# A change to a kernel

A Trainium2 kernel in raw Bass. Each change is traced through the code before it is run; then its result is given, and at the end why.

## The inputs

The reference program's inputs, by name, type and shape:

~~~text
x: float32 [16, 112, 256]
ctx_1024: float32 [16, 375, 256]
mask_1x1xSxS2_if1: int32 [1, 1, 112, 375]
mask_BxS2_bf1: bool [16, 375]
L0_attn_Wqkv: float32 [256, 768]
L0_attn_bqkv: float32 [768]
L0_attn_Wproj: float32 [256, 256]
L0_attn_bproj: float32 [256]
L0_attn_gamma: float32 []
L0_xattn_W_q: float32 [256, 256]
L0_xattn_W_k: float32 [256, 256]
L0_xattn_W_v: float32 [256, 256]
L0_xattn_W_o: float32 [256, 256]
L0_ffn_gate_w: float32 [256, 8]
L0_ffn_gate_b: float32 [8]
L0_ffn_w1: float32 [8, 256, 1024]
L0_ffn_b1: float32 [8, 1024]
L0_ffn_w2: float32 [8, 1024, 256]
L0_ffn_b2: float32 [8, 256]
L0_ffn_ws1: float32 [256, 1024]
L0_ffn_bs1: float32 [1024]
L0_ffn_ws2: float32 [1024, 256]
L0_ffn_bs2: float32 [256]
L1_attn_Wq: float32 [256, 256]
L1_attn_bq: float32 [256]
L1_attn_Wk: float32 [256, 256]
L1_attn_bk: float32 [256]
L1_attn_Wv: float32 [256, 256]
L1_attn_bv: float32 [256]
L1_attn_Wo: float32 [256, 256]
L1_attn_bo: float32 [256]
L1_attn_J_attn: float32 [16, 16, 16]
L1_attn_lambda_attn: float32 []
L1_xattn_W_q: float32 [256, 256]
L1_xattn_b_q: float32 [256]
L1_xattn_W_kv: float32 [256, 512]
L1_xattn_b_kv: float32 [512]
L1_xattn_W_o: float32 [256, 256]
L1_xattn_b_o: float32 [256]
L1_ffn_q_w: float32 [1024, 256]
L1_ffn_k_w: float32 [1024, 256]
L1_ffn_v_w: float32 [64, 256, 128]
L1_ffn_o_w: float32 [64, 128, 256]
L1_ffn_sel_v_w: float32 [64, 256]
L1_ffn_sel_o_w: float32 [64, 256]
L1_ffn_route_scale: float32 [1]
~~~

## The kernel

This version passes the check below. Parts that the changes do not touch are left out, as marked.

~~~python
from contextlib import ExitStack
import concourse.bass as bass
from concourse import mybir
F32 = mybir.dt.float32
F32R = mybir.dt.float32r
U8 = mybir.dt.uint8
I32 = mybir.dt.int32
ALU = mybir.AluOpType
ACT = mybir.ActivationFunctionType
AX = mybir.AxisListType
B, T, D = 16, 112, 256
TOK = B * T
P = 128
DC = D // P
S2 = 375
KT, KP = 3, 125
CB = 4
NC = B // CB
CT = CB * T
H, HD = 16, 16
EPS = 1e-5
NEG = 4.0e9
ds = bass.ds
# ... lines 24 to 34 left out
    def sb(self, name, shape, dt=F32):
        return self.stack.enter_context(self.nc.sbuf_tensor(f"{self.name}_{name}", shape, dt))
# ... lines 37 to 40 left out
    def sem(self, name):
        self.sems.append(self.nc.alloc_semaphore(f"{self.name}_{name}"))
        return self.sems[-1]
    def block(self):
        return self.stack.enter_context(self.nc.Block())
class Chain:
    def __init__(self, engine, sem, base=0):
        self.engine, self.sem, self.base, self.n = engine, sem, base, 0
    def link(self, instruction, passed=None):
        self.n += 1
        instruction.then_inc(self.sem, 1)
        if passed is None:
            self.engine.wait_ge(self.sem, self.base + self.n)
        else:
            wait_apart(self.engine, passed, (self.sem, self.base + self.n))
def wait(engine, sem, count):
    if not isinstance(count, int) or count > 0:
        engine.wait_ge(sem, count)
def wait_apart(engine, passed, *waits):
    for sem, count in waits:
        wait(engine, sem, count)
    if not all(isinstance(count, int) for sem, count in waits):
# ... lines 63 to 67 left out
def rows(ap, n):
    return ap.rearrange("(a n) -> a n", a=1).broadcast_to([n, ap.shape[0]])
def column(ap, m):
    return ap[m * P:(m + 1) * P].rearrange("(p a) -> p a", a=1)
def stage_load(nc, x_in, x, xt, ident):
    with Stage(nc, "load") as s:
        ps = s.banks("ps", 4)
        loaded, ident_zero, ident_ready = s.sem("loaded"), s.sem("ident_zero"), s.sem("ident_ready")
        transposed, xt_ready = s.sem("transposed"), s.sem("xt_ready")
        block = s.block()
        @block.sync
        def _(sp):
            sp.dma_start(x[:], x_in.rearrange("b t d -> t b d")).then_inc(loaded, 16)
        @block.gpsimd
        def _(pool):
            pool.memset(ident[:], 0.0).then_inc(ident_zero, 1)
            pool.wait_ge(ident_zero, 1)
            pool.affine_select(out=ident[:], in_=ident[:], compare_op=ALU.not_equal, fill=1.0, base=0,
                               pattern=[[-1, P]], channel_multiplier=1).then_inc(ident_ready, 1)
        @block.tensor
        def _(pe):
            pe.wait_ge(loaded, 16)
            pe.wait_ge(ident_ready, 1)
            for c in range(NC):
                for d in range(DC):
                    n = c * DC + d
                    if n >= 4:
                        pe.wait_ge(xt_ready, n - 3)
                    for j in range(CB):
                        last = nc.tensor.transpose(ps[:, n % 4, j * T:(j + 1) * T],
                                                   x[:, c * CB + j, d * P:(d + 1) * P], ident[0:T, 0:T])
                    last.then_inc(transposed, 1)
        @block.scalar
        def _(act):
            for n in range(NC * DC):
                c, d = n // DC, n % DC
                act.wait_ge(transposed, n + 1)
                nc.scalar.copy(xt[:, d, c * CT:(c + 1) * CT], ps[:, n % 4, 0:CT]).then_inc(xt_ready, 1)
def stage_decay_attention(nc, x, xt, ident, Wqkv, bqkv, Wproj, bproj, gamma):
    with Stage(nc, "decay") as s:
# ... lines 108 to 133 left out
        ps = s.banks("ps", 8)
# ... lines 135 to 137 left out
        xs_ready, qk_done, v_done, qk_ready = (s.sem(n) for n in ("xs_ready", "qk_done", "v_done", "qk_ready"))
        chain = s.sem("chain")
        s_done, shifted, exped, normed = s.sem("s_done"), s.sem("shifted"), s.sem("exped"), s.sem("normed")
# ... lines 141 to 143 left out
        block = s.block()
        CHAIN = 12
        @block.sync
        def _(sp):
            sp.dma_start(w[:], Wqkv.rearrange("(c p) n -> p c n", p=P)).then_inc(w_loaded, 16)
            sp.dma_start(wp[:], Wproj.rearrange("(c p) n -> p c n", p=P)).then_inc(w_loaded, 16)
            for m in range(4):
                sp.dma_start(qk_bias[:, m:m + 1], column(bqkv, m)).then_inc(w_loaded, 16)
            sp.dma_start(v_bias[:], rows(bqkv[2 * D:3 * D], T)).then_inc(w_loaded, 16)
            sp.dma_start(y_bias[:], rows(bproj, T)).then_inc(w_loaded, 16)
            sp.dma_start(gam[:], rows(gamma, T)).then_inc(gam_loaded, 16)
        @block.gpsimd
        def _(pool):
            c = Chain(pool, pool_chain)
            pool.memset(half[:], -0.5).then_inc(half_ready, 1)
            c.link(pool.iota(power[:], pattern=[[-1, T]], base=0, channel_multiplier=1,
                             allow_small_or_imprecise_dtypes=True))
# ... lines 161 to 163 left out
            pool.affine_select(out=mask[:], in_=mask[:], compare_op=ALU.is_ge, fill=0.0, base=0,
                               pattern=[[-1, T]], channel_multiplier=1).then_inc(mask_ready, 1)
# ... lines 166 to 274 left out
def stage_cross_attention(nc, name, x, xt, ident, ctx, weights, transposed, biases, mask, mask_by_batch):
    with Stage(nc, name) as s:
# ... lines 277 to 313 left out
        ps = s.banks("ps", 8)
# ... lines 315 to 324 left out
        s_done, s_max, exped, t_done = (s.sem(n) for n in ("s_done", "s_max", "exped", "t_done"))
# ... lines 326 to 328 left out
        xn_ready, xt_done, xt_ready, chain = (s.sem(n) for n in ("xn_ready", "xt_done", "xt_ready", "chain"))
# ... lines 330 to 333 left out
        block = s.block()
# ... lines 335 to 445 left out
        def _(pe):
# ... lines 447 to 498 left out
            def values(b, parity, h):
                wait_turned_read(pe, b, h)
                if h == 0:
                    wait(pe, o_read, b)
                r = h % 4 * 32
                for t in range(KT):
                    last = nc.tensor.matmul(ps[r:r + 32, OUT, h // 4 * T:(h // 4 + 1) * T], vv[parity][:, t, h, :],
                                            pt[:, h % NB, t * T:(t + 1) * T], start=t == 0, stop=t == KT - 1)
                last.then_inc(pv_done, 1)
# ... lines 508 to 557 left out
        def _(act):
# ... lines 559 to 580 left out
            def exponent(b, parity, h):
                act.wait_ge(s_max, b * H + h + 1)
                wait(act, t_done, b * H + h - NB + 1)
                nc.scalar.activation(pr[:, h % NB, :], sc[:, h % NB, :], ACT.Exp, bias=mn[parity][:, h:h + 1],
                                     scale=-1.0, accum_out=rs[parity][:, h:h + 1]).then_inc(exped, 1)
# ... lines 586 to 589 left out
            def tail(b, part):
# ... lines 591 to 597 left out
                else:
                    act.wait_ge(xt_done, b + 1)
                    nc.scalar.copy(xt[:, :, ds(b * T, T)], ps[:, TAIL, 0:DC * T].rearrange("p (a b) -> p a b", a=DC))\
                        .then_inc(xt_ready, 1)
            TAIL_AT = {5: 0, 9: 1, 15: 2}
            FRONT_AT = {0: 0, 1: 1, 4: 2, 5: 3, 7: 4}
            def batch(b, parity, first, last):
# ... lines 605 to 616 stand in the diff
                        tail(b - 1, TAIL_AT[i])
            for u in range(ACT_UNITS):
                front(0, 0, u)
# ... lines 620 to 626 left out
        def _(dve):
            pre = Chain(dve, chain)
# ... lines 629 to 661 left out
            def maximum(b, parity, h):
                wait_apart(dve, dve_passed, (s_done, b * H + h + 1), (exped, b * H + h - NB + 1))
                mask_of = masked[parity if mask_by_batch else 0]
                nc.vector.tensor_tensor_reduce(out=sc[:, h % NB, :], in0=ps[0:T, SCORES + h % 2, 0:S2], in1=mask_of[:],
                                               scale=-0.25, scalar=3e38, op0=ALU.add, op1=ALU.min,
# ... lines 667 to 716 left out
def stage_coupled_attention(nc, x, xt, ident, weights, biases, J, lam):
    with Stage(nc, "coupled") as s:
# ... lines 719 to 721 left out
        HP = P // HD
# ... lines 723 to 756 left out
        ps = s.banks("ps", 8)
# ... lines 758 to 761 left out
        xs_ready, qk_done, v_done, j_done = (s.sem(n) for n in ("xs_ready", "qk_done", "v_done", "j_done"))
        qk_ready, tanh_ready, v_ready, qj_ready, k_ready = (s.sem(n) for n in ("qk_ready", "tanh_ready", "v_ready", "qj_ready", "k_ready"))
        s_done, shifted, exped, summed, t_done, pt_ready, pv_done = (
            s.sem(n) for n in ("s_done", "shifted", "exped", "summed", "t_done", "pt_ready", "pv_done"))
        o_read, t1_done, otok_ready, t2_done = (s.sem(n) for n in ("o_read", "t1_done", "otok_ready", "t2_done"))
        o_ready, y_done, var_ready, rstd_ready = (s.sem(n) for n in ("o_ready", "y_done", "var_ready", "rstd_ready"))
        xn_ready, xt_done, xt_ready, chain = (s.sem(n) for n in ("xn_ready", "xt_done", "xt_ready", "chain"))
        CHAIN = G + 5
        LOADS = 11 + H
        block = s.block()
# ... lines 772 to 792 left out
        def _(pool):
# ... lines 794 to 800 left out
            c.link(pool.affine_select(out=head_mask[:], in_=head_mask[:], compare_op=ALU.is_ge, fill=0.0, base=0,
                                      pattern=[[-HD, HP]], channel_multiplier=1))
            pool.affine_select(out=head_mask[:], in_=head_mask[:], compare_op=ALU.is_ge, fill=0.0, base=HD - 1,
                               pattern=[[HD, HP]], channel_multiplier=-1).then_inc(const_ready, 1)
# ... lines 805 to 815 left out
        def _(pe):
# ... lines 817 to 864 left out
            def values(b, parity, g):
                pe.wait_ge(pt_ready, b * G + g + 1)
                if g == 0:
                    wait(pe, o_read, b)
                    pe.wait_ge(v_ready, b + 1)
                for j in range(GH):
                    last = nc.tensor.matmul(ps[j * 32:j * 32 + 32, OUT, g * T:(g + 1) * T], vv[parity][:, g * GH + j, :],
                                            pt[:, g % NB, j, :], start=True, stop=True)
                last.then_inc(pv_done, 1)
# ... lines 874 to 898 left out
            def steps(b, parity, first, last):
# ... lines 900 to 923 left out
        def _(act):
# ... lines 925 to 928 left out
            def front(b, parity, u):
# ... lines 930 to 946 left out
                else:
                    act.wait_ge(j_done, b + 1)
                    nc.scalar.activation(qj[parity][:].rearrange("p a b -> p (a b)"), bank0[:, 0:DC * T], ACT.Identity,
                                         scale=lam4[:]).then_inc(qj_ready, 1)
            bank0 = ps[:, FRONT, :]
            def exponent(b, g):
                act.wait_ge(shifted, b * G + g + 1)
                wait(act, t_done, b * G + g - NB + 1)
                wait(act, summed, b * G + g - NB + 1)
                nc.scalar.activation(pr[:, g % NB], sc[:, g % NB], ACT.Exp, scale=0.25).then_inc(exped, 1)
# ... lines 957 to 996 left out
        def _(dve):
# ... lines 998 to 1022 left out
            def tail(b, parity, part, ch):
                if part == 0:
                    dve.wait_ge(summed, b * G + G)
                    ch.link(nc.vector.reciprocal(ri[:], rs[parity][:]))
                    dve.wait_ge(t1_done, b + 1)
                    nc.vector.tensor_tensor(otok[:], ps[0:T, TAIL, :].rearrange("p (h e) -> p h e", e=32)[:, :, 0:HD],
                                            ri[:].unsqueeze(2).broadcast_to([T, H, HD]), ALU.mult).then_inc(otok_ready, 1)
# ... lines 1030 to 1036 left out
                else:
                    dve.wait_ge(rstd_ready, b + 1)
                    wait(dve, x_stored, b)
                    nc.vector.tensor_scalar(xn[:], y[:], mv[:, 0:1], rstd[:], ALU.subtract, ALU.mult).then_inc(xn_ready, 1)
# ... lines 1041 to 1060 left out
            ch = Chain(dve, chain, B * CHAIN - 5)
            for part in range(3):
                tail(B - 1, 1, part, ch)
def split_tokens(nc, s, act, dve, xt, xh, xl, high_ready, low_ready):
    for c in range(NC):
        cols = slice(c * CT, (c + 1) * CT)
        if act is not None:
            nc.scalar.copy(xh[:, :, cols], xt[:, :, cols]).then_inc(high_ready, 1)
        if dve is not None:
            dve.wait_ge(high_ready, c + 1)
            nc.vector.tensor_sub(xl[:, :, cols], xt[:, :, cols], xh[:, :, cols].bitcast(F32)).then_inc(low_ready, 1)
def top_two(nc, chain, ramp, values, best, second, sel1, sel2, work, groups, E):
    def wide(v):
# ... lines 1074 to 1086 stand in the diff
        gb = s.sb("gb", [T, E])
        b2_all = s.sb("b2_all", [E + 1, D])
        ramp = s.sb("ramp", [T, E])
        logits = s.sb("logits", [T, B, E])
        best, second, work, share, rest = (s.sb(n, [T, B]) for n in ("best", "second", "work", "share", "rest"))
        sel1, sel2 = (s.sb(n, [T, B, E]) for n in ("sel1", "sel2"))
        comb = s.sb("comb", [T, B, E + 1])
        ps = s.banks("ps", 8)
        loaded, ramp_ready, logits_done, chain_sem = (s.sem(n) for n in ("loaded", "ramp_ready", "logits_done", "chain"))
        gap_ready, exped, comb_ready, turned, comb_t_ready, bias_done, acc_ready = (
            s.sem(n) for n in ("gap_ready", "exped", "comb_ready", "turned", "comb_t_ready", "bias_done", "acc_ready"))
        block = s.block()
        @block.sync
        def _(sp):
            sp.dma_start(gw[:], gate_w.rearrange("(c p) e -> p c e", p=P)).then_inc(loaded, 16)
            sp.dma_start(gb[:], rows(gate_b, T)).then_inc(loaded, 16)
            sp.dma_start(b2_all[0:E, :], b2).then_inc(loaded, 16)
            sp.dma_start(b2_all[E:E + 1, :], bs2.rearrange("(a n) -> a n", a=1)).then_inc(loaded, 16)
        @block.gpsimd
        def _(pool):
            pool.iota(ramp[:], pattern=[[-1, E]], base=E, channel_multiplier=0,
                      allow_small_or_imprecise_dtypes=True)
            pool.memset(comb[:], 1.0).then_inc(ramp_ready, 1)
        @block.tensor
        def _(pe):
            pe.wait_ge(loaded, 64)
# ... lines 1113 to 1116 left out
            last.then_inc(logits_done, 1)
# ... lines 1118 to 1131 left out
        def _(act):
            act.wait_ge(gap_ready, 1)
            nc.scalar.activation(share[:], work[:], ACT.Exp).then_inc(exped, 1)
            for c in range(NC):
                act.wait_ge(turned, c + 1)
                nc.scalar.copy(comb_t[:, c * CT:(c + 1) * CT], ps[0:E + 1, 1 + c, 0:CT]).then_inc(comb_t_ready, 1)
        @block.vector
        def _(dve):
            c = Chain(dve, chain_sem)
            dve.wait_ge(ramp_ready, 1)
            dve.wait_ge(loaded, 64)
# ... lines 1143 to 1149 stand in the diff
            c.link(nc.vector.reciprocal(rest[:], rest[:]))
            c.link(nc.vector.tensor_mul(share[:], share[:], rest[:]))
            c.link(nc.vector.tensor_tensor(sel1[:], sel1[:], rest[:].unsqueeze(2).broadcast_to([T, B, E]), ALU.mult))
            c.link(nc.vector.tensor_tensor(sel2[:], sel2[:], share[:].unsqueeze(2).broadcast_to([T, B, E]), ALU.mult))
            nc.vector.tensor_add(comb[:, :, 0:E], sel1[:], sel2[:]).then_inc(comb_ready, 1)
            for n in range(NC * DC):
                dve.wait_ge(bias_done, n + 1)
                cols = slice(n // DC * CT, (n // DC + 1) * CT)
                nc.vector.tensor_add(acc[:, n % DC, cols], ps[:, 5 + n % 2, 0:CT], xt[:, n % DC, cols]).then_inc(acc_ready, 1)
def stage_moe(nc, x, xt, ident, w1, b1, w2, ws1, bs1, ws2, comb_t, acc, E, HID):
    HT = HID // P
    with Stage(nc, "moe") as s:
        xh, xl = (s.sb(n, [P, DC, TOK], F32R) for n in ("xh", "xl"))
# ... lines 1163 to 1171 left out
        gate = s.sb("gate", [P, 2, CT])
# ... lines 1173 to 1175 left out
        ps = s.banks("ps", 8)
# ... lines 1177 to 1179 left out
        x_high, x_low, up_done, gelu_done, chain, h_ready, down_done = (
            s.sem(n) for n in ("x_high", "x_low", "up_done", "gelu_done", "chain", "h_ready", "down_done"))
# ... lines 1182 to 1184 left out
        block = s.block()
# ... lines 1186 to 1198 left out
        def _(sp):
            sp.dma_start(w1_raw[:], ws1.rearrange("(c p) n -> p c n", p=P)).then_inc(w_loaded, 16)
            sp.dma_start(w2_raw[:], ws2.rearrange("(m p) n -> p m n", p=P)).then_inc(w_loaded, 16)
            sp.dma_start(b1_rows[0:E * HT, :], b1.rearrange("e (m p) -> (e m) p", p=P)).then_inc(b_loaded, 16)
            sp.dma_start(b1_rows[E * HT:(E + 1) * HT, :], bs1.rearrange("(m p) -> m p", p=P)).then_inc(b_loaded, 16)
            with sp.Fori(0, E) as e:
                sp.wait_ge(w_low, e * PIECES + PIECES)
                sp.dma_start(w1_raw[:].unsqueeze(1), w1[ds(e, 1)].rearrange("a (c p) n -> p a c n", p=P)).then_inc(w_loaded, 16)
                sp.dma_start(w2_raw[:].unsqueeze(1), w2[ds(e, 1)].rearrange("a (m p) n -> p a m n", p=P)).then_inc(w_loaded, 16)
        @block.gpsimd
        def _(pool):
            pool.memset(ones[:], 1.0).then_inc(ones_ready, 1)
# ... lines 1211 to 1326 left out
def stage_moe_norm(nc, x, xt, ident, acc):
    with Stage(nc, "moenorm") as s:
# ... lines 1329 to 1333 left out
        ps = s.banks("ps", 8)
        turned, chain, half_ready, var_ready, rstd_ready, x_ready, xt_done, xt_ready = (
            s.sem(n) for n in ("turned", "chain", "half_ready", "var_ready", "rstd_ready", "x_ready", "xt_done", "xt_ready"))
        block = s.block()
# ... lines 1338 to 1340 left out
        def _(pool):
            pool.memset(half[:], -0.5).then_inc(half_ready, 1)
            pool.wait_ge(half_ready, 1)
            for c in range(NC):
                pool.wait_ge(var_ready, c + 1)
                pool.tensor_tensor(rstd[:, c * CB:(c + 1) * CB], var[:, c * CB:(c + 1) * CB],
                                   half[:, c * CB:(c + 1) * CB], ALU.pow).then_inc(rstd_ready, 1)
# ... lines 1348 to 1362 left out
        def _(act):
            for c in range(NC):
                for k in range(DC):
                    act.wait_ge(xt_done, c * DC + k + 1)
                    nc.scalar.copy(xt[:, k, c * CT:(c + 1) * CT], ps[:, 2 * c + k, 0:CT]).then_inc(xt_ready, 1)
        @block.vector
        def _(dve):
# ... lines 1370 to 1382 left out
            def scale(c):
                dve.wait_ge(rstd_ready, c + 1)
                for b in range(c * CB, c * CB + CB):
                    last = nc.vector.tensor_scalar(x[:, b, :], token_major(b), mv[:, b, 0:1], rstd[:, b:b + 1],
                                                   ALU.subtract, ALU.mult)
                last.then_inc(x_ready, 1)
            for c in range(NC):
                statistics(c)
# ... lines 1391 to 1422 stand in the diff
            pe.wait_ge(sel_ready, 1)
            for b in range(B):
                for k in range(DC):
                    last = nc.tensor.matmul(ps[0:T, b // CB, b % CB * P:(b % CB + 1) * P], xt[:, k, b * T:(b + 1) * T],
                                            sel[:, k, :], start=k == 0, stop=k == DC - 1)
                if b % CB == CB - 1:
                    last.then_inc(logits_done, 1)
        @block.scalar
# ... lines 1431 to 1463 stand in the diff
        vw = [[s.sb(f"vw{b}{i}", [P, DC, E * PW], F32R) for i in range(2)] for b in range(2)]
        ow = [[s.sb(f"ow{b}{i}", [P, E, D], F32R) for i in range(2)] for b in range(2)]
        qkw = [s.sb(f"qkw{i}", [P, DC, 2 * P], F32R) for i in range(2)]
        qk = s.sb("qk", [P, 2, TOK])
# ... lines 1468 to 1474 stand in the diff
        pr = s.sb("pr", [T, CB, T])
        pt = s.sb("pt", [T, CB, T])
        rs = s.sb("rs", [T, CB])
# ... lines 1478 to 1489 stand in the diff
            head(0, 0, True, False)
            with engine.Fori(0, (HS - 2) // 2) as i:
                head(i * 2 + 1, 1, False, False)
                head(i * 2 + 2, 0, False, False)
            head(HS - 1, 1, False, True)
            drain()
        def chunk_of(h, b):
            c, step = b // CB - 1, b % CB
            return h * NC + c, c % NC, step
        def v_pieces(parity):
            return [(v_raw[:, k].rearrange("p e d -> p (e d)"), vw[parity][0][:, k, :], vw[parity][1][:, k, :])
                    for k in range(DC)]
# ... lines 1502 to 1507 stand in the diff
            def load_v(h):
                for k in range(DC):
                    sp.dma_start(v_raw[:, k], v_w[ds(h * E, E), k * P:(k + 1) * P, :].rearrange("e p d -> p e d"))\
                        .then_inc(v_loaded, 16)
            def load_qk(h):
                sp.dma_start(qk_raw[:, 0, :], q_w[ds(h * PW, PW)]).then_inc(qk_loaded, 16)
# ... lines 1514 to 1519 stand in the diff
            with sp.Fori(1, HS) as h:
                sp.wait_ge(vw_low, h * DC)
                load_v(h)
                sp.wait_ge(qkw_turned, h)
# ... lines 1524 to 1532 stand in the diff
                for k in range(DC):
                    for n in range(2):
                        last = nc.tensor.transpose(ps[:, QUERIES, k * 2 * P + n * P:k * 2 * P + (n + 1) * P],
                                                   qk_raw[:, n, k * P:(k + 1) * P], ident[:])
                last.then_inc(qkw_turned, 1)
            def queries(h, c):
                pe.wait_ge(qkw_low, h + 1)
                for n in range(2):
                    wait(pe, qk_ready, (h * NC + c) * 2 + n - 1)
                    for k in range(DC):
                        last = split_product(nc, ps[:, QUERIES + n, 0:CT], [a[:, k, n * P:(n + 1) * P] for a in qkw],
                                             [a[:, k, c * CT:(c + 1) * CT] for a in (xh, xl)], k == 0, k == DC - 1)
                    last.then_inc(qk_done, 1)
            def values(h, parity, b):
                slot = h * B + b
                if b == 0:
                    pe.wait_ge(vw_low, h * DC + DC)
                for n in range(2):
                    wait(pe, (v_dve, v_act)[n], slot)
                    for k in range(DC):
                        last = split_product(nc, ps[0:T, VALUES + n, :], [a[:, k, b * T:(b + 1) * T] for a in (xh, xl)],
                                             [a[:, k, n * EH * PW:(n + 1) * EH * PW] for a in vw[parity]],
                                             k == 0, k == DC - 1)
                    last.then_inc(values_done, 1)
            def outputs(h, parity, b):
# ... lines 1558 to 1560 left out
                if b == 0:
                    pe.wait_ge(ow_low, h * 2 + 2)
# ... lines 1563 to 1567 left out
            def attend(chunk, c, step):
                if step == 0:
                    pe.wait_ge(qk_ready, chunk * 2 + 2)
                    wait(pe, shifted, chunk)
# ... lines 1572 to 1575 left out
                    last.then_inc(s_done, 1)
                elif step == 1:
                    pe.wait_ge(exped, chunk + 1)
                    wait(pe, ct_low, chunk)
# ... lines 1580 to 1582 left out
                elif step == 2:
                    pe.wait_ge(pt_ready, chunk + 1)
                    pe.wait_ge(v_ready, (chunk + 1) * CB)
# ... lines 1586 to 1589 left out
            def head(h, parity, first, last):
                for b in range(B):
                    if not first or b >= CB:
                        attend(*chunk_of(h, b))
# ... lines 1594 to 1597 left out
                    values(h, parity, b)
                    if not first:
                        outputs(h - 1, 1 - parity, b)
            def drain():
                for b in range(B):
                    if b < CB:
                        attend(*chunk_of(HS, b))
                    outputs(HS - 1, 1, b)
            turn_weights(0)
# ... lines 1607 to 1613 stand in the diff
            def weights_turned(h):
                act.wait_ge(qkw_turned, h + 1)
                nc.scalar.copy(qkw[0][:].rearrange("p a b -> p (a b)"), ps[:, QUERIES, :]).then_inc(qkw_high, 1)
            def queries(h, c):
# ... lines 1618 to 1632 stand in the diff
                    act.wait_ge(shifted, chunk + 1)
                    wait(act, t_done, chunk)
                    wait(act, summed, chunk)
                    nc.scalar.activation(pr[:], sc[:], ACT.Exp, scale=SCALE).then_inc(exped, 1)
                elif step == 1:
                    act.wait_ge(t_done, chunk + 1)
                    wait(act, c_done, chunk)
                    nc.scalar.copy(pt[:].rearrange("p a b -> p (a b)"), ps[0:T, TURNED, 0:CT]).then_inc(pt_ready, 1)
                elif step == 2:
                    act.wait_ge(c_done, chunk + 1)
                    nc.scalar.copy(cth[:, c * CT:(c + 1) * CT], ps[:, TURNED, 0:CT]).then_inc(ct_high, 1)
            def head(h, parity, first, last):
                for b in range(B):
                    if not first or b >= CB:
                        attend(*chunk_of(h, b))
                    if b == QK_AT and not last:
# ... lines 1649 to 1655 stand in the diff
                        raw, high, low = v_pieces(1 - parity)[V_AT[b]]
                        nc.scalar.copy(high, raw).then_inc(vw_high, 1)
                    if b in O_AT:
                        if O_AT[b] == 0:
                            act.wait_ge(o_loaded, h * 16 + 16)
                        raw, high, low = o_pieces(parity)[O_AT[b]]
                        nc.scalar.copy(high, raw).then_inc(ow_high, 1)
            def drain():
                for b in range(CB):
                    attend(*chunk_of(HS, b))
            weights_turned(0)
# ... lines 1667 to 1673 stand in the diff
            def weights_turned(h):
# ... lines 1675 to 1685 stand in the diff
                dve.wait_ge(v_act, slot + 1)
                nc.vector.reduce_sum(v[:, b, :], vt[:, b % 2].rearrange("p e d -> p d e"), axis=AX.X).then_inc(v_ready, 1)
            def outputs(h, b, pairs):
                slot = h * B + b
                for n in pairs:
                    dve.wait_ge(out_done, slot * EH + n + 1)
                    for i in range(2):
                        e = 2 * n + i
                        dve.wait_ge(out_step, slot * E + e + 4)
# ... lines 1695 to 1701 stand in the diff
                    bank = ps[0:T, SCORES, 0:CT].rearrange("p (a b) -> p a b", a=CB)
                    nc.vector.reduce_max(mx[:], bank, axis=AX.X).then_inc(mx_ready, 1)
                    dve.wait_ge(mx_ready, chunk + 1)
                    wait(dve, exped, chunk)
                    nc.vector.tensor_tensor(sc[:], bank, mx[:].unsqueeze(2).broadcast_to([T, CB, T]), ALU.subtract)\
                        .then_inc(shifted, 1)
                elif step == 1:
                    dve.wait_ge(exped, chunk + 1)
                    nc.vector.reduce_sum(rs[:], pr[:], axis=AX.X).then_inc(summed, 1)
# ... lines 1711 to 1733 stand in the diff
                        outputs(h - 1, b, (0, 1))
                    values_sum(h, b)
                    if not first:
                        outputs(h - 1, b, (2, 3))
                    if b in V_AT and not last:
                        raw, high, low = v_pieces(1 - parity)[V_AT[b]]
                        dve.wait_ge(vw_high, h * DC + DC + V_AT[b] + 1)
                        nc.vector.tensor_sub(low, raw, high.bitcast(F32)).then_inc(vw_low, 1)
                    if b in O_AT:
                        raw, high, low = o_pieces(parity)[O_AT[b]]
                        dve.wait_ge(ow_high, h * 2 + O_AT[b] + 1)
                        nc.vector.tensor_sub(low, raw, high.bitcast(F32)).then_inc(ow_low, 1)
# ... lines 1746 to 1752 stand in the diff
            dve.sem_inc(out_step, 4)
            weights_turned(0)
            over_heads(dve, head, drain)
def stage_final_norm(nc, x, out):
    with Stage(nc, "final") as s:
# ... lines 1758 to 1762 left out
        half_ready, chain, var_ready, rstd_ready, y_ready, stored = (
            s.sem(n) for n in ("half_ready", "chain", "var_ready", "rstd_ready", "y_ready", "stored"))
        block = s.block()
        @block.gpsimd
        def _(pool):
            pool.memset(half[:], -0.5).then_inc(half_ready, 1)
            pool.wait_ge(half_ready, 1)
            for c in range(NC):
                part = slice(c * CB, (c + 1) * CB)
                pool.wait_ge(var_ready, c + 1)
                pool.tensor_tensor(rstd[:, part], var[:, part], half[:, part], ALU.pow).then_inc(rstd_ready, 1)
# ... lines 1774 to 1792 left out
        def _(sp):
            for c in range(NC):
                part = slice(c * CB, (c + 1) * CB)
                sp.wait_ge(y_ready, c + 1)
                sp.dma_start(out[part].rearrange("b t d -> t b d"), x[:, part, :]).then_inc(stored, 16)
            sp.wait_ge(stored, 16 * NC)
# ... lines 1799 to 1801 left out
        block = s.block()
        @block.sync
        def _(sp):
            sp.dma_start(out.rearrange("b t d -> t b d"), x[:]).then_inc(stored, 16)
            sp.wait_ge(stored, 16)
def build(nc, i, out, stages=(1, 2, 3, 4, 5, 6)):
    with Stage(nc, "all") as s:
        x = s.sb("x", [T, B, D])
        xt = s.sb("xt", [P, DC, TOK])
        ident = s.sb("ident", [P, P])
# ... lines 1812 to 1819 left out
        if 3 in stages:
            E, _, HID = i["L0_ffn_w1"].shape
            with Stage(nc, "experts") as f:
                comb_t = f.sb("comb_t", [E + 1, TOK])
                acc = f.sb("acc", [P, DC, TOK])
                stage_moe_routes(nc, x, xt, ident, i["L0_ffn_gate_w"], i["L0_ffn_gate_b"], i["L0_ffn_b2"],
                                 i["L0_ffn_bs2"], comb_t, acc, E)
                stage_moe(nc, x, xt, ident, i["L0_ffn_w1"], i["L0_ffn_b1"], i["L0_ffn_w2"], i["L0_ffn_ws1"],
                          i["L0_ffn_bs1"], i["L0_ffn_ws2"], comb_t, acc, E, HID)
                stage_moe_norm(nc, x, xt, ident, acc)
        if 4 in stages:
            stage_coupled_attention(nc, x, xt, ident, [i["L1_attn_W" + n] for n in "qkvo"],
                                    [i["L1_attn_b" + n] for n in "qkvo"], i["L1_attn_J_attn"],
                                    i["L1_attn_lambda_attn"])
        if 5 in stages:
            kv, kvb = i["L1_xattn_W_kv"], i["L1_xattn_b_kv"]
            stage_cross_attention(nc, "cross1", x, xt, ident, i["ctx_1024"],
                                  [i["L1_xattn_W_q"], kv[:, 0:D], kv[:, D:2 * D], i["L1_xattn_W_o"]], [False] * 4,
                                  [i["L1_xattn_b_q"], kvb[0:D], kvb[D:2 * D], i["L1_xattn_b_o"]],
                                  i["mask_BxS2_bf1"], True)
        if 6 in stages:
            HE, _, PW = i["L1_ffn_v_w"].shape
# ... lines 1842 to 1852 stand in the diff
_INS = [
    "x", "ctx_1024", "mask_1x1xSxS2_if1", "mask_BxS2_bf1", "L0_attn_Wqkv", "L0_attn_bqkv", "L0_attn_Wproj",
    "L0_attn_bproj", "L0_attn_gamma", "L0_xattn_W_q", "L0_xattn_W_k", "L0_xattn_W_v", "L0_xattn_W_o",
# ... lines 1856 to 1858 left out
    "L1_xattn_W_kv", "L1_xattn_b_kv", "L1_xattn_W_o", "L1_xattn_b_o", "L1_ffn_q_w", "L1_ffn_k_w", "L1_ffn_v_w",
    "L1_ffn_o_w", "L1_ffn_sel_v_w", "L1_ffn_sel_o_w", "L1_ffn_route_scale",
]
def kernel(**inputs):
    import numpy as _np
    import concourse.bacc as _bacc
    from concourse import mybir as _mybir
    from concourse.bass_utils import run_bass_kernel_spmd as _run
# ... lines 1867 to 1877 left out
~~~

## The check

Each version is built for the chip and then run in the instruction-level simulator with its race detector on. The run must end, and the outputs must be finite and agree with the reference within bounds. A version can fail by a data race, a semaphore race, a deadlock, NaN or inf, wrong values, a read of memory that it has not written, or a refusal by the build. The simulator fills memory that was never written with NaN and refuses most reads of bytes that still belong to an earlier tile.

## Change 1, to the kernel above

~~~diff
--- before.py
+++ after.py
@@ -605,12 +605,12 @@
                 for i in range(H):
                     if not first and TAIL_AT.get(i) == 0:
                         tail(b - 1, 0)
-                    exponent(b, parity, i)
                     if (i - EL) % 2 == 1:
                         if i >= EL:
                             evacuate(b, i - EL)
                         elif not first:
                             evacuate(b - 1, i - EL + H)
+                    exponent(b, parity, i)
                     if not last and i in FRONT_AT:
                         front(b + 1, 1 - parity, FRONT_AT[i])
                     if not first and TAIL_AT.get(i, 0) > 0:
@@ -1074,13 +1074,19 @@
         return v[:].unsqueeze(2).broadcast_to([T, groups, E])
     for n, (top, sel) in enumerate(((best, sel1), (second, sel2))):
         chain.link(nc.vector.reduce_max(top[:], values[:], axis=AX.X))
+        yield
         chain.link(nc.vector.tensor_tensor(sel[:], values[:], wide(top), ALU.is_equal))
+        yield
         chain.link(nc.vector.tensor_tensor(sel[:], sel[:], ramp[:].unsqueeze(1).broadcast_to([T, groups, E]), ALU.mult))
+        yield
         chain.link(nc.vector.reduce_max(work[:], sel[:], axis=AX.X))
+        yield
         chain.link(nc.vector.tensor_tensor(sel[:], sel[:], wide(work), ALU.is_equal))
+        yield
         if n == 0:
             chain.link(nc.vector.scalar_tensor_tensor(out=values[:], in0=sel[:], scalar=-3e38, in1=values[:],
                                                       op0=ALU.mult, op1=ALU.add))
+            yield
 def stage_moe_routes(nc, x, xt, ident, gate_w, gate_b, b2, bs2, comb_t, acc, E):
     with Stage(nc, "routes") as s:
         gw = s.sb("gw", [P, DC, E])
@@ -1143,7 +1149,8 @@
             dve.wait_ge(logits_done, 1)
             c.link(nc.vector.tensor_tensor(logits[:], ps[0:T, 0, 0:B * E].rearrange("p (b e) -> p b e", e=E),
                                            gb[:].unsqueeze(1).broadcast_to([T, B, E]), ALU.add))
-            top_two(nc, c, ramp, logits, best, second, sel1, sel2, work, B, E)
+            for _ in top_two(nc, c, ramp, logits, best, second, sel1, sel2, work, B, E):
+                pass
             nc.vector.tensor_sub(work[:], second[:], best[:]).then_inc(gap_ready, 1)
             dve.wait_ge(exped, 1)
             c.link(nc.vector.tensor_scalar_add(rest[:], share[:], 1.0))
@@ -1391,32 +1398,21 @@
                 if c:
                     scale(c - 1)
             scale(NC - 1)
-def stage_switch_routes(nc, xt, ident, sel_v_w, sel_o_w, route_scale, gates, groups, E):
-    GR = B * groups
-    with Stage(nc, "switchroutes") as s:
+def stage_switch_logits(nc, xt, xh, xl, ident, sel_v_w, sel_o_w, ex):
+    with Stage(nc, "switchlogits") as s:
         sel_rows = s.sb("sel_rows", [P, D])
         sel = s.sb("sel", [P, DC, P])
-        scale = s.sb("scale", [T, 1])
-        ramp = s.sb("ramp", [T, E])
-        ex = s.sb("ex", [T, GR, E])
-        best, second, work = (s.sb(n, [T, GR]) for n in ("best", "second", "work"))
-        sel1, sel2 = (s.sb(n, [T, GR, E]) for n in ("sel1", "sel2"))
         ps = s.banks("ps", 5)
-        loaded, ramp_ready, sel_turned, sel_ready, logits_done, exped, chain = (
-            s.sem(n) for n in ("loaded", "ramp_ready", "sel_turned", "sel_ready", "logits_done", "exped", "chain"))
+        loaded, sel_turned, sel_ready, logits_done, x_high, x_low = (
+            s.sem(n) for n in ("loaded", "sel_turned", "sel_ready", "logits_done", "x_high", "x_low"))
         block = s.block()
         @block.sync
         def _(sp):
             sp.dma_start(sel_rows[0:P // 2, :], sel_v_w).then_inc(loaded, 16)
             sp.dma_start(sel_rows[P // 2:P, :], sel_o_w).then_inc(loaded, 16)
-            sp.dma_start(scale[:], rows(route_scale, T)).then_inc(loaded, 16)
-        @block.gpsimd
-        def _(pool):
-            pool.iota(ramp[:], pattern=[[-1, E]], base=E, channel_multiplier=0,
-                      allow_small_or_imprecise_dtypes=True).then_inc(ramp_ready, 1)
         @block.tensor
         def _(pe):
-            pe.wait_ge(loaded, 48)
+            pe.wait_ge(loaded, 32)
             for k in range(DC):
                 last = nc.tensor.transpose(ps[:, 4, k * P:(k + 1) * P], sel_rows[:, k * P:(k + 1) * P], ident[:])
             last.then_inc(sel_turned, 1)
@@ -1431,33 +1427,47 @@
         def _(act):
             act.wait_ge(sel_turned, 1)
             nc.scalar.copy(sel[:].rearrange("p a b -> p (a b)"), ps[:, 4, 0:D]).then_inc(sel_ready, 1)
-            n = GR // NC
+            split_tokens(nc, s, act, None, xt, xh, xl, x_high, x_low)
             for c in range(NC):
                 act.wait_ge(logits_done, c + 1)
-                nc.scalar.activation(ex[:, c * n:(c + 1) * n, :].rearrange("p a b -> p (a b)"), ps[0:T, c, :], ACT.Exp,
-                                     scale=-1.0).then_inc(exped, 1)
+                nc.scalar.activation(ex[:, c * CB:(c + 1) * CB, :].rearrange("p a b -> p (a b)"), ps[0:T, c, :], ACT.Exp,
+                                     scale=-1.0)
         @block.vector
         def _(dve):
-            c = Chain(dve, chain)
-            dve.wait_ge(ramp_ready, 1)
-            dve.wait_ge(loaded, 48)
-            dve.wait_ge(exped, NC)
-            c.link(nc.vector.tensor_scalar_add(ex[:], ex[:], 1.0))
-            c.link(nc.vector.reciprocal(ex[:], ex[:]))
-            top_two(nc, c, ramp, ex, best, second, sel1, sel2, work, GR, E)
-            c.link(nc.vector.tensor_add(work[:], best[:], second[:]))
-            c.link(nc.vector.tensor_scalar_max(work[:], work[:], 1e-9))
-            c.link(nc.vector.reciprocal(work[:], work[:]))
-            c.link(nc.vector.tensor_scalar(work[:], work[:], scale[:], None, ALU.mult))
-            for sel_n, value in ((sel1, best), (sel2, second)):
-                c.link(nc.vector.tensor_mul(value[:], value[:], work[:]))
-                c.link(nc.vector.tensor_tensor(sel_n[:], sel_n[:], value[:].unsqueeze(2).broadcast_to([T, GR, E]), ALU.mult))
-            c.link(nc.vector.tensor_add(gates[:].rearrange("p b (g e) -> p (b g) e", e=E), sel1[:], sel2[:]))
-def stage_switch(nc, x, xt, ident, q_w, k_w, v_w, o_w, gates, HS, E, PW):
+            split_tokens(nc, s, None, dve, xt, xh, xl, x_high, x_low)
+LINKS = 22
+def choose_gates(nc, chain, ramp, scale, ex, h, gate, best, second, work, sel1, sel2, chosen, E):
+    groups = 2 * B
+    chain.link(nc.vector.tensor_scalar_add(gate[:].rearrange("p (b o) e -> p b o e", o=2),
+                                           ex[:].rearrange("p b (o g) -> p b o g", o=2)[:, :, :, ds(h * E, E)], 1.0))
+    yield
+    chain.link(nc.vector.reciprocal(gate[:], gate[:]))
+    yield
+    yield from top_two(nc, chain, ramp, gate, best, second, sel1, sel2, work, groups, E)
+    chain.link(nc.vector.tensor_add(work[:], best[:], second[:]))
+    yield
+    chain.link(nc.vector.tensor_scalar_max(work[:], work[:], 1e-9))
+    yield
+    chain.link(nc.vector.reciprocal(work[:], work[:]))
+    yield
+    chain.link(nc.vector.tensor_scalar(work[:], work[:], scale[:], None, ALU.mult))
+    yield
+    for sel, value in ((sel1, best), (sel2, second)):
+        chain.link(nc.vector.tensor_mul(value[:], value[:], work[:]))
+        yield
+        chain.link(nc.vector.tensor_tensor(sel[:], sel[:], value[:].unsqueeze(2).broadcast_to([T, groups, E]), ALU.mult))
+        yield
+    chain.link(nc.vector.tensor_add(chosen[:].rearrange("p b o e -> p (b o) e"), sel1[:], sel2[:]))
+    yield
+def stage_switch(nc, x, xh, xl, ident, q_w, k_w, v_w, o_w, route_scale, ex, HS, E, PW):
     SCALE = float(PW) ** -0.5
     EH = E // 2
     with Stage(nc, "switch") as s:
-        xh, xl = (s.sb(n, [P, DC, TOK], F32R) for n in ("xh", "xl"))
+        scale = s.sb("scale", [T, 1])
+        ramp = s.sb("ramp", [T, E])
+        gate, sel1, sel2 = (s.sb(n, [T, 2 * B, E]) for n in ("gate", "sel1", "sel2"))
+        best, second, work = (s.sb(n, [T, 2 * B]) for n in ("best", "second", "work"))
+        chosen = [s.sb(f"chosen{i}", [T, B, 2, E]) for i in range(2)]
         v_raw = s.sb("v_raw", [P, DC, E, PW])
         o_raw = s.sb("o_raw", [P, E, D])
         qk_raw = s.sb("qk_raw", [P, 2, D])
@@ -1468,7 +1478,6 @@
         cth, ctl = (s.sb(n, [P, TOK], F32R) for n in ("cth", "ctl"))
         v = s.sb("v", [T, B, PW])
         vt = s.sb("vt", [T, 2, E, PW])
-        gv = s.sb("gv", [T, B, E])
         go = s.sb("go", [T, B, E])
         mx = s.sb("mx", [T, CB])
         sc = s.sb("sc", [T, CB, T])
@@ -1478,12 +1487,12 @@
         ri = s.sb("ri", [T, CB])
         ps = s.banks("ps", 8)
         VALUES, OUTPUTS, QUERIES, SCORES, TURNED = 0, 2, 4, 6, 7
-        names = ("v_loaded", "o_loaded", "qk_loaded", "x_high", "x_low", "vw_high", "vw_low", "ow_high", "ow_low",
-                 "qkw_turned", "qkw_high", "qkw_low", "gv_ready", "qk_done", "qk_ready", "values_done", "v_act", "v_dve",
+        names = ("v_loaded", "o_loaded", "qk_loaded", "scale_loaded", "ramp_ready", "vw_high", "vw_low", "ow_high", "ow_low",
+                 "qkw_turned", "qkw_high", "qkw_low", "chain", "qk_done", "qk_ready", "values_done", "v_act", "v_dve",
                  "v_ready", "s_done", "mx_ready", "shifted", "exped", "summed", "ri_ready", "go_ready", "t_done",
                  "pt_ready", "c_done", "ct_high", "ct_low", "out_done", "out_step")
-        (v_loaded, o_loaded, qk_loaded, x_high, x_low, vw_high, vw_low, ow_high, ow_low, qkw_turned, qkw_high, qkw_low,
-         gv_ready, qk_done, qk_ready, values_done, v_act, v_dve, v_ready, s_done, mx_ready, shifted, exped, summed,
+        (v_loaded, o_loaded, qk_loaded, scale_loaded, ramp_ready, vw_high, vw_low, ow_high, ow_low, qkw_turned, qkw_high, qkw_low,
+         chain, qk_done, qk_ready, values_done, v_act, v_dve, v_ready, s_done, mx_ready, shifted, exped, summed,
          ri_ready, go_ready, t_done, pt_ready, c_done, ct_high, ct_low, out_done, out_step) = (s.sem(n) for n in names)
         block = s.block()
         def over_heads(engine, head, drain):
@@ -1502,6 +1511,7 @@
         def o_pieces(parity):
             return [(o_raw[:, n:n + EH, :], ow[parity][0][:, n:n + EH, :], ow[parity][1][:, n:n + EH, :])
                     for n in (0, EH)]
+        CHOOSE_AT = range(1, 12)
         V_AT, O_AT, QK_AT = {3: 0, 5: 1}, {7: 0, 9: 1}, 14
         @block.sync
         def _(sp):
@@ -1514,6 +1524,7 @@
                 sp.dma_start(qk_raw[:, 1, :], k_w[ds(h * PW, PW)]).then_inc(qk_loaded, 16)
             def load_o(h):
                 sp.dma_start(o_raw[:], o_w[ds(h * E, E)].rearrange("e p d -> p e d")).then_inc(o_loaded, 16)
+            sp.dma_start(scale[:], rows(route_scale, T)).then_inc(scale_loaded, 16)
             load_v(0)
             load_qk(0)
             load_o(0)
@@ -1524,9 +1535,12 @@
                 load_qk(h)
                 sp.wait_ge(ow_low, h * 2)
                 load_o(h)
+        @block.gpsimd
+        def _(pool):
+            pool.iota(ramp[:], pattern=[[-1, E]], base=E, channel_multiplier=0,
+                      allow_small_or_imprecise_dtypes=True).then_inc(ramp_ready, 1)
         @block.tensor
         def _(pe):
-            pe.wait_ge(x_low, NC)
             def turn_weights(h):
                 pe.wait_ge(qk_loaded, h * 32 + 32)
                 wait(pe, qk_ready, h * NC * 2)
@@ -1607,7 +1621,6 @@
             over_heads(pe, head, drain)
         @block.scalar
         def _(act):
-            split_tokens(nc, s, act, None, xt, xh, xl, x_high, x_low)
             act.wait_ge(v_loaded, DC * 16)
             for raw, high, low in v_pieces(0):
                 nc.scalar.copy(high, raw).then_inc(vw_high, 1)
@@ -1618,15 +1631,15 @@
                 for n in range(2):
                     act.wait_ge(qk_done, (h * NC + c) * 2 + n + 1)
                     nc.scalar.copy(qk[:, n, c * CT:(c + 1) * CT], ps[:, QUERIES + n, 0:CT]).then_inc(qk_ready, 1)
-            def values(h, b):
+            def values(h, parity, b):
                 slot = h * B + b
                 if b == 0:
-                    act.wait_ge(gv_ready, h + 1)
+                    act.wait_ge(chain, (h + 1) * LINKS)
                 act.wait_ge(values_done, slot * 2 + 2)
                 wait(act, v_ready, slot - 1)
                 for e in range(EH):
                     last = nc.scalar.activation(vt[:, b % 2, EH + e, :], ps[0:T, VALUES + 1, e * PW:(e + 1) * PW], ACT.Copy,
-                                                scale=gv[:, b, EH + e:EH + e + 1])
+                                                scale=chosen[parity][:, b, 0, EH + e:EH + e + 1])
                 last.then_inc(v_act, 1)
             def attend(chunk, c, step):
                 if step == 0:
@@ -1649,7 +1662,7 @@
                         weights_turned(h + 1)
                     if b % CB == 1:
                         queries(h, b // CB)
-                    values(h, b)
+                    values(h, parity, b)
                     if b in V_AT and not last:
                         if V_AT[b] == 0:
                             act.wait_ge(v_loaded, (h + 2) * DC * 16)
@@ -1667,7 +1680,13 @@
             over_heads(act, head, drain)
         @block.vector
         def _(dve):
-            split_tokens(nc, s, None, dve, xt, xh, xl, x_high, x_low)
+            def choose(h, parity):
+                return choose_gates(nc, Chain(dve, chain, h * LINKS), ramp, scale, ex, h, gate, best, second, work,
+                                    sel1, sel2, chosen[parity], E)
+            dve.wait_ge(scale_loaded, 16)
+            dve.wait_ge(ramp_ready, 1)
+            for _ in choose(0, 0):
+                pass
             for n, (raw, high, low) in enumerate(v_pieces(0)):
                 dve.wait_ge(vw_high, n + 1)
                 nc.vector.tensor_sub(low, raw, high.bitcast(F32)).then_inc(vw_low, 1)
@@ -1675,11 +1694,11 @@
                 dve.wait_ge(qkw_high, h + 1)
                 nc.vector.tensor_sub(qkw[1][:].rearrange("p a b -> p (a b)"), ps[:, QUERIES, :],
                                      qkw[0][:].bitcast(F32).rearrange("p a b -> p (a b)")).then_inc(qkw_low, 1)
-            def values(h, b):
+            def values(h, parity, b):
                 slot = h * B + b
                 dve.wait_ge(values_done, slot * 2 + 1)
                 nc.vector.tensor_tensor(vt[:, b % 2, 0:EH, :], ps[0:T, VALUES, :].rearrange("p (e d) -> p e d", e=EH),
-                                        gv[:, b, 0:EH].unsqueeze(2).broadcast_to([T, EH, PW]), ALU.mult).then_inc(v_dve, 1)
+                                        chosen[parity][:, b, 0, 0:EH].unsqueeze(2).broadcast_to([T, EH, PW]), ALU.mult).then_inc(v_dve, 1)
             def values_sum(h, b):
                 slot = h * B + b
                 dve.wait_ge(v_dve, slot + 1)
@@ -1695,7 +1714,7 @@
                         nc.vector.scalar_tensor_tensor(out=x[:, b, :], in0=ps[0:T, OUTPUTS + n % 2, i * D:(i + 1) * D],
                                                        scalar=go[:, b, e:e + 1], in1=x[:, b, :], op0=ALU.mult,
                                                        op1=ALU.add).then_inc(out_step, 1)
-            def attend(chunk, c, step, h):
+            def attend(chunk, c, step, parity):
                 if step == 0:
                     dve.wait_ge(s_done, chunk + 1)
                     wait(dve, shifted, chunk)
@@ -1711,23 +1730,28 @@
                     dve.wait_ge(summed, chunk + 1)
                     nc.vector.reciprocal(ri[:], rs[:]).then_inc(ri_ready, 1)
                     dve.wait_ge(ri_ready, chunk + 1)
-                    nc.vector.tensor_tensor(go[:, c * CB:(c + 1) * CB, :],
-                                            gates[:, c * CB:(c + 1) * CB, ds((h + HS) * E, E)],
+                    nc.vector.tensor_tensor(go[:, c * CB:(c + 1) * CB, :], chosen[parity][:, c * CB:(c + 1) * CB, 1, :],
                                             ri[:].unsqueeze(2).broadcast_to([T, CB, E]), ALU.mult).then_inc(go_ready, 1)
                 elif step == 2:
                     dve.wait_ge(ct_high, chunk + 1)
                     nc.vector.tensor_sub(ctl[:, c * CT:(c + 1) * CT], ps[:, TURNED, 0:CT],
                                          cth[:, c * CT:(c + 1) * CT].bitcast(F32)).then_inc(ct_low, 1)
             def head(h, parity, first, last):
-                wait(dve, v_act, h * B)
-                nc.vector.tensor_copy(gv[:], gates[:, :, ds(h * E, E)]).then_inc(gv_ready, 1)
-                dve.wait_ge(gv_ready, h + 1)
+                if not last:
+                    steps = choose(h + 1, 1 - parity)
                 for b in range(B):
                     if not first or b >= CB:
-                        attend(*chunk_of(h, b), h if b >= CB else h - 1)
+                        attend(*chunk_of(h, b), parity if b >= CB else 1 - parity)
                     if b == QK_AT and not last:
                         weights_turned(h + 1)
-                    values(h, b)
+                    values(h, parity, b)
+                    if not last and b in CHOOSE_AT:
+                        if b == CHOOSE_AT[-1]:
+                            wait(dve, v_act, h * B)
+                            wait(dve, v_dve, h * B)
+                            wait(dve, go_ready, h * NC)
+                        for _ in range(2):
+                            next(steps, None)
                     if not first:
                         if b % CB == 0:
                             dve.wait_ge(go_ready, (h - 1) * NC + b // CB + 1)
@@ -1746,7 +1770,7 @@
             def drain():
                 for b in range(B):
                     if b < CB:
-                        attend(*chunk_of(HS, b), HS - 1)
+                        attend(*chunk_of(HS, b), 1)
                     if b % CB == 0:
                         dve.wait_ge(go_ready, (HS - 1) * NC + b // CB + 1)
                     outputs(HS - 1, b, range(EH))
@@ -1842,11 +1866,11 @@
             HS = i["L1_ffn_q_w"].shape[0] // PW
             E = HE // HS
             with Stage(nc, "switchgates") as f:
-                gates = f.sb("gates", [T, B, 2 * HE])
-                stage_switch_routes(nc, xt, ident, i["L1_ffn_sel_v_w"], i["L1_ffn_sel_o_w"], i["L1_ffn_route_scale"],
-                                    gates, 2 * HS, E)
-                stage_switch(nc, x, xt, ident, i["L1_ffn_q_w"], i["L1_ffn_k_w"], i["L1_ffn_v_w"], i["L1_ffn_o_w"],
-                             gates, HS, E, PW)
+                ex = f.sb("ex", [T, B, 2 * HE])
+                xh, xl = (f.sb(n, [P, DC, TOK], F32R) for n in ("xh", "xl"))
+                stage_switch_logits(nc, xt, xh, xl, ident, i["L1_ffn_sel_v_w"], i["L1_ffn_sel_o_w"], ex)
+                stage_switch(nc, x, xh, xl, ident, i["L1_ffn_q_w"], i["L1_ffn_k_w"], i["L1_ffn_v_w"],
+                             i["L1_ffn_o_w"], i["L1_ffn_route_scale"], ex, HS, E, PW)
             stage_final_norm(nc, x, out)
         else:
             stage_store(nc, x, out)
~~~

### Trace

1. Hunks in order.
 - Cross attention, ACT `batch`: `exponent(b, parity, i)` moves behind the two `evacuate` branches (semaphores `exped`, `t_done`).
 - `top_two` becomes a generator, and `stage_moe_routes` drains it.
 - `stage_switch_routes` becomes `stage_switch_logits`: it writes `ex` [T, B, 128] and `xh`/`xl`. The `exped`, `ramp` and `scale` work leaves.
 - `choose_gates` is new, with `LINKS = 22`, on `gate`, `sel1`, `sel2`, `best`, `second`, `work` and `chosen`.
 - `stage_switch`: new buffers, `gv` gone, semaphores renamed, Pool `iota`, a `scale` DMA, and the PE wait on `x_low` gone.
 - ACT `values` waits on `chain`. DVE gets a prelude `choose(0, 0)` and two links per b in `CHOOSE_AT`. `attend` takes a parity.
 - `build`: `ex`, `xh` and `xl` live in "switchgates".

2. Does the ACT reorder deadlock? `evacuate(b, i - EL)` needs head i-EL turned, and turning needs its `exped`. The branch `elif not first: evacuate(b - 1, i - EL + H)` only runs for i < EL, so it has meaning only with EL of at least 1. Then `exponent(i - EL)` was issued in an earlier trip. On DVE, `maximum(h)` waits for `exped` at b*H+h-NB+1, an older head as well. The bodies of `evacuate` and the PE order are left out. Nothing printed makes evacuation of i-EL depend on exponent i.

3. `top_two` in routes: `for _ in top_two(...): pass` runs every link before `tensor_sub(work, second, best)`. It yields 6 times for n=0 and 5 for n=1, with the same instructions as before. Closed.

4. Sizes. `sel_rows` has 64+64 rows, so HE=64. Each VALUES bank of 512 words holds EH*PW, and PW=128 fits `ct` on P partitions, so EH=4, E=8, HS=8. Logits per bank are CB*128 = 512, and `ex[:, c*CB:(c+1)*CB, :]` holds 4*128 = 512. The old view, 64 groups of 8, is the same order. Heads' v gates sit at h*8 and o gates at 64+h*8; `"p b (o g) -> p b o g", o=2` gives g=64 and `ds(h * E, E)` picks exactly those two runs. At h=7 the run is 56..63, in bounds. The operand has three free dimensions (16, 2, 8) beside the partition one.

5. Link count. `choose_gates`: 2 (add, reciprocal) + 11 (`top_two`) + 4 + 2*2 + 1 = 22 = `LINKS`. `CHOOSE_AT` is b = 1..11, two `next` calls each, 22. The first `next` runs link 1; the 22nd runs the `chosen` add and stops at its yield. No link is lost, and `Chain` waits after each. The chain value after head h's gates is (h+1)*22: prelude 22, head 0 raises it to 44, head 6 to 176. Head 7 has `last` true and runs none. Links are incremented by DVE alone.

6. Who writes `chosen` before its reads? Head h reads `chosen[parity]`. Head 0: the prelude writes `chosen[0]` before `values(0, 0, 0)`. Head 1 (parity 1) reads what head 0 wrote with `choose(1, 1)`. Head 2 (parity 0) reads head 1's `choose(2, 0)`. ACT at b==0 waits `chain >= (h+1)*LINKS`: 22, 44, ..., 176. DVE's own reads follow its chain wait; that wait matters since the Trainium skill's VectorE page says the engine's DRAIN does not make a same-engine read-after-write safe.

7. Is `chosen[1 - parity]` overwritten while head h-1 still reads it? Only link 22 writes it, at b=11. Readers: ACT `values` of head h-1, closed by `wait(dve, v_act, h * B)` (head 1: 16); DVE `values`, by `v_dve >= h*B`; the `go` product, by `go_ready >= h*NC`. In head h, b<CB handles chunk h*NC-1, so head h-1's last `go` has been issued by b=3. At head 0 the counts are integer 0 and skipped. All three waits refer to issued work, so no cycle forms.

8. Parity passed to `attend`: b>=CB gives chunk h*NC+c and `parity`; b<CB gives the previous head's chunk 3 and `1 - parity`. In `drain` the chunk is head 7's and the argument is 1, head 7's parity. Right in each case.

9. Scratch: `gate`, `sel1`, `sel2`, `best`, `second` and `work` are single. They are touched only by DVE links, each awaited before the next, and by no interleaved `attend`, `outputs` or `values_sum`. `ramp` is awaited by `ramp_ready`, `scale` by `scale_loaded >= 16`, both before the first link.

10. Removed waits. The DVE head start lost `wait(dve, v_act, h * B)`. Did it also guard `vt`? `values_sum(h-1, 15)` already waits `v_act >= slot+1 = h*16`, so nothing is lost. The `gv_ready` wait protected only `gv`, now gone. The PE's `x_low` wait goes with the split: `xh` and `xl` are now written one block earlier.

11. Is the earlier block complete before the next reads? `ex`'s last activation has no increment, and nobody waits for the last `x_low`. `stage_load` likewise writes `xt` with `xt_ready` going to 8 while PE waits only to 4, and later blocks read it. So the block end must order an engine's outstanding work; the Stage exit itself is left out. A drain, per the Trainium skill's PSUM page, waits for the engine to go fully idle, which would cover an instruction without an increment too. Within the block, PE reads `xt` as ACT reads it, no conflict; DVE waits `high_ready`.

12. Deadlock at the start: the DVE prelude waits on `scale_loaded` (first SP DMA) and `ramp_ready` (Pool) only. ACT first copies the high halves of `v_pieces(0)`, raises `vw_high` and runs `weights_turned(0)`, and then waits on `chain` in head 0. No cycle.

13. Space in `stage_switch`, bytes per partition. x 16384, xt 14336, ident 512 = 31232. `ex` 8192, `xh`/`xl` 28672: 68096. Raw weights 8192+8192+2048: 86528. `vw` and `ow` 65536: 152064. `qkw` 4096, `qk` 14336: 170496. `cth`/`ctl` 14336, `v` 8192, `vt` 8192: 201216. `go` 512, `sc`/`pr`/`pt` 5376, `mx`/`rs`/`ri` 48: 207152. New: `gate`/`sel1`/`sel2` 3072, `best`/`second`/`work` 384, `chosen` 2048, `ramp` 32, `scale` 4: 212692. The Trainium skill's SBUF page gives 224-16, about 208 KiB usable, here taken as about 212,800 bytes. It fits by about 100 bytes; rounding four small tiles up to 32 bytes takes 76 of them. Tensors in lines 1812 to 1819, or built-in constants, could eat that, but none is printed.

14. Values: 1/(1+exp(-x)), the top two, the 1e-9 floor and the `scale` product are the same operations per group as before. PSUM banks are unchanged, and new operands are SBUF fp32 starting at partition 0, legal for VectorE and for ACT's `[T, 1]` scale.

15. Weighing. No fault was met on a printed line. The riskiest new access is link 22's write of `chosen[1 - parity]` against ACT's reads, closed by `wait(dve, v_act, h * B)`. The residual risk is the narrow SBUF total, a build refusal, and then the unseen block end. A pass is forecast.

Verdict before the run: it passes the check (chance of passing: 80 in 100).

### Result

The version passed the check.

## Why change 1 passed

A near version deadlocked:

~~~text
DeadlockException: Deadlock detected!
simulate(): machine quiescent with 44 timeline(s) still parked — deadlock:
  core 0 I-12099: parked on SemWait { wait: SyncWait { sync_type: semaphore, id: 108, ant_name: Some("switch_ow_low"), wait_mode: sem_ge_reg, wait_value: None, wait_reg: Some("SP_tmp_12074") }, receive_overhead_ns: 0 }
  core 0 I-12146: parked on SemWait { wait: SyncWait { sync_type: semaphore, id: 116, ant_name: Some("switch_v_act"), wait_mode: sem_ge_imm, wait_value: Some(1), wait_reg: None }, receive_overhead_ns: 29 }
~~~

From that version to this one:

~~~diff
--- before.py
+++ after.py
@@ -1436,5 +1436,5 @@
         def _(dve):
             split_tokens(nc, s, None, dve, xt, xh, xl, x_high, x_low)
-LINKS = 23
+LINKS = 22
 def choose_gates(nc, chain, ramp, scale, ex, h, gate, best, second, work, sel1, sel2, chosen, E):
     groups = 2 * B
@@ -1512,5 +1512,5 @@
             return [(o_raw[:, n:n + EH, :], ow[parity][0][:, n:n + EH, :], ow[parity][1][:, n:n + EH, :])
                     for n in (0, EH)]
-        CHOOSE_AT = range(1, 13)
+        CHOOSE_AT = range(1, 12)
         V_AT, O_AT, QK_AT = {3: 0, 5: 1}, {7: 0, 9: 1}, 14
         @block.sync
~~~

The fragile place is the hand-kept count `LINKS`. ACT takes head h's gates after `act.wait_ge(chain, (h + 1) * LINKS)`, and `Chain(dve, chain, h * LINKS)` starts from the same constant. `choose_gates` makes 2 + 11 + 4 + 4 + 1 = 22 increments, so `LINKS = 22` is met exactly by the prelude `choose(0, 0)`.

In the near version `LINKS = 23`. The prelude leaves `chain` at 22, while ACT's first `values` waits for 23. DVE would add another link only at b = 1, but at b = 0 `values_sum(0, 0)` waits `v_act` at 1, which ACT never raises. The message shows I-12146 parked on `switch_v_act` with wait value 1, likely that wait; ACT's `chain` wait is not among the printed entries. The SP wait on `switch_ow_low` is likely downstream. The rule comes from the code: a threshold must be reachable by increments that do not themselves depend on what the waiter issues behind the wait.

The second edit places the guards. With `range(1, 12)`, link 22 falls at b = 11, behind the waits on `v_act`, `v_dve` and `go_ready`. With `range(1, 13)` those waits would come at b = 12, after link 22 had overwritten `chosen[1 - parity]`. That placement alone is not run.

The trace in hindsight. The forecast was right. Step 5 decided it, counting 22 links against `LINKS = 22` and against 11 trips of two `next` calls; step 7 closed the overwrite of `chosen`. Recounted: 22, 44 and 176 for the chain, and 212692 bytes against about 212,800. Step 2 rested on left-out bodies of `evacuate` and the PE order, step 11 on an unseen block end, and step 13 on unprinted allocations. The result settles in the simulator that the build accepts the space and that the block end orders `ex`, `xh` and `xl`; it says nothing about the chip.

To carry over. When a chain of awaited instructions is turned into a generator spread over a loop, count its increments against the constant that other engines wait on, and check that waits that cover the readers stand ahead of the last write, on the trip that issues that write or an earlier one.
